# A change to a kernel

A Trainium2 kernel in raw Bass. Each change is traced through the code before it is run; then its result is given, and at the end why.

## The inputs

From the reference program:

~~~python
kernel_name = 'mk_dlrm_tower_d1_rec_r8_c9d72b'
~~~

The reference program's inputs, by name, type and shape:

~~~text
dense_ctx: float32 [1024, 16]
ids: int32 [1024, 39]
tbl_0: float32 [1000, 16]
tbl_1: float32 [1000, 16]
tbl_2: float32 [1250, 16]
tbl_3: float32 [125000, 16]
tbl_4: float32 [12500, 16]
tbl_5: float32 [1000, 16]
tbl_6: float32 [12500, 16]
tbl_7: float32 [1250, 16]
tbl_8: float32 [1000, 16]
tbl_9: float32 [1250, 16]
tbl_10: float32 [1250, 16]
tbl_11: float32 [1000, 16]
tbl_12: float32 [1000, 16]
tbl_13: float32 [125000, 16]
tbl_14: float32 [1000, 16]
tbl_15: float32 [1250, 16]
tbl_16: float32 [125000, 16]
tbl_17: float32 [1000, 16]
tbl_18: float32 [1250, 16]
tbl_19: float32 [125000, 16]
tbl_20: float32 [1000, 16]
tbl_21: float32 [12500, 16]
tbl_22: float32 [1000, 16]
tbl_23: float32 [1250, 16]
tbl_24: float32 [1250, 16]
tbl_25: float32 [12500, 16]
tbl_26: float32 [1250, 16]
tbl_27: float32 [125000, 16]
tbl_28: float32 [125000, 16]
tbl_29: float32 [125000, 16]
tbl_30: float32 [12500, 16]
tbl_31: float32 [1250, 16]
tbl_32: float32 [125000, 16]
tbl_33: float32 [125000, 16]
tbl_34: float32 [1000, 16]
tbl_35: float32 [1000, 16]
tbl_36: float32 [125000, 16]
tbl_37: float32 [1250, 16]
tbl_38: float32 [12500, 16]
W_top1: float32 [272, 512]
b_top1: float32 [512]
W_top2: float32 [512, 256]
b_top2: float32 [256]
W_top3: float32 [256, 1]
L0_rec_w0: float32 [1521, 128]
L0_rec_b0: float32 [128]
L0_rec_w1: float32 [4992, 128]
L0_rec_b1: float32 [128]
L0_rec_w2: float32 [4992, 128]
L0_rec_b2: float32 [128]
~~~

## The kernel

This version passes the check below.

~~~python
from contextlib import ExitStack
import numpy as np
import concourse.bass as bass
from concourse import mybir
ALU = mybir.AluOpType
ACT = mybir.ActivationFunctionType
F32 = mybir.dt.float32
F32R = mybir.dt.float32r
I32 = mybir.dt.int32
P = 128
F = 39
D = 16
S = 128
BATCH = 1024
POINTS = BATCH * D
BLOCK_SAMPLES = P // D
QBLOCKS = 4
QPOINTS = QBLOCKS * P
QUADS = POINTS // QPOINTS
QSAMPLES = QBLOCKS * BLOCK_SAMPLES
SEGQ = 8
SEGMENTS = QUADS // SEGQ
SEGB = SEGQ * QSAMPLES
DISTS = F // 2 + 1
DT = 3
TILES = -(-DISTS // DT)
ROWS = DT * F
LAST_ROWS = (DISTS - (TILES - 1) * DT) * F
GROUPS = 10
GW = 4 * S
FX = F + 1
RING = 5
PARTS = P // F
LROWS = PARTS * F
LOOKUPS = -(-QSAMPLES // PARTS)
H1, H2 = 512, 256
ACT_GROUPS = (0, 2, 4, 5, 7, 9)
DVE_GROUPS = {1: 0, 3: 2, 6: 5, 8: 7}
SLOT = {0: 0, 4: 1, 2: 2, 5: 3, 7: 4, 9: 5}
NA, ND, SLOTS = len(ACT_GROUPS), len(DVE_GROUPS), len(SLOT)
STORED = 16 * 2 * PARTS
CHAIN = 4
LOOKS = (range(0), range(0, 2), range(2, 8), range(8, LOOKUPS))
POOL_SPLIT = ()
DVE_SPLIT = (4, 5, 6)
SPLIT = POOL_SPLIT + DVE_SPLIT
NSPLIT = len(SPLIT)
LATER = ((5,), (6,), (), (), (), (), (), ())
FIRST_LOOKS = 5
EARLY = 5
XD_AHEAD = QBLOCKS
def bass_dlrm_cin_tower(nc, t):
    with ExitStack() as ctx:
        def sb(name, shape, dt=F32):
            return ctx.enter_context(nc.sbuf_tensor(name, shape, dt))
        def psum(name, shape):
            return ctx.enter_context(nc.psum_tensor(name, shape, F32))
        def sem(name):
            return ctx.enter_context(nc.semaphore(name))
        ident = sb("ident", [P, P])
        mask = sb("mask", [P, BLOCK_SAMPLES])
        idx = sb("idx", [LROWS, QUADS * LOOKUPS], I32)
        idx_raw = sb("idx_raw", [LROWS, QUADS * LOOKUPS], I32)
        idx_now = sb("idx_now", [LROWS, LOOKUPS], I32)
        base = sb("base", [LROWS, 1])
        looked = sb("looked", [LROWS, LOOKUPS, D])
        fields = sb("fields", [ROWS, QPOINTS])
        pairs = sb("pairs", [P, TILES, QPOINTS])
        pairs_h = sb("pairs_h", [P, NSPLIT, QPOINTS], F32R)
        pairs_l = sb("pairs_l", [P, NSPLIT, QPOINTS], F32R)
        w0 = sb("w0", [ROWS, TILES, S])
        w0t = sb("w0t", [ROWS, TILES, S])
        w0h = sb("w0h", [ROWS, NSPLIT, S], F32R)
        w0l = sb("w0l", [ROWS, NSPLIT, S], F32R)
        w1h = sb("w1h", [P, F * S], F32R)
        w1l = sb("w1l", [P, F * S], F32R)
        w2 = sb("w2", [P, F, S])
        b0 = sb("b0", [P, 1])
        b2 = sb("b2", [P, 1])
        b2x = sb("b2x", [P, 1])
        x = sb("x", [P, QBLOCKS, FX])
        vh = sb("vh", [P, QPOINTS], F32R)
        vl = sb("vl", [P, QPOINTS], F32R)
        m = sb("m", [P, 2, SLOTS, GW])
        r = sb("r", [P, 2, SLOTS // 2, GW])
        y = sb("y", [P, 2, S])
        xd = sb("xd", [P, XD_AHEAD, FX, BLOCK_SAMPLES])
        g = sb("g", [P, FX, SEGB])
        z1 = sb("z1", [P, BATCH])
        z2 = sb("z2", [P, BATCH])
        bt1 = sb("bt1", [P, H1 // P])
        bt2 = sb("bt2", [P, H2 // P])
        wt3 = sb("wt3", [P, H2 // P])
        w1raw = g[:].rearrange("p i b -> p (i b)")[:, 0:F * S]
        idx_f = r[0:LROWS, 0, 0, 0:QUADS * LOOKUPS]
        wt1 = pairs[:, 0:2, :]
        wt2 = pairs[:, 2:4, :].rearrange("p a (c n) -> p (a c) n", n=H2)
        wt1d = pairs[0:D, 4, :]
        dense = pairs[0:D, 5:7, :]
        hidden = m[:].rearrange("p a c n -> p (a c) n")
        h1 = hidden[:, 0:8, :].rearrange("p (a f) n -> p a f n", a=2)
        h2 = hidden[:, 8:12, :].rearrange("p (a f) n -> p a f n", a=2)
        out_row = r[0:1, 0, 0:2, :]
        pt = psum("pt", [P, RING, GW])
        pv = psum("pv", [P, QPOINTS])
        pg = psum("pg", [P, GW])
        px = psum("px", [P, GW])
        pxt = px[:, 0:QBLOCKS * F].rearrange("p (c i) -> p c i", i=F)
        pz = px[:, SEGB:2 * SEGB]
        idx_in = sem("idx_in")
        consts_in = sem("consts_in")
        w0_in = sem("w0_in")
        w1_in = sem("w1_in")
        w2_in = sem("w2_in")
        mlp_in = sem("mlp_in")
        prep = sem("prep")
        idx_ready = sem("idx_ready")
        w0_ready = sem("w0_ready")
        w0h_ready = sem("w0h_ready")
        w0l_ready = sem("w0l_ready")
        w1h_ready = sem("w1h_ready")
        w1l_ready = sem("w1l_ready")
        b2_ready = sem("b2_ready")
        idx_staged = sem("idx_staged")
        looked_up = sem("looked_up")
        xt_stored = sem("xt_stored")
        fields_in = sem("fields_in")
        pairs_in = [sem(f"pairs_in{i}") for i in range(TILES)]
        pairs_ready = sem("pairs_ready")
        pairs_rounded = sem("pairs_rounded")
        pool_split = sem("pool_split")
        dve_split = sem("dve_split")
        pairs_used = sem("pairs_used")
        xt_turned = sem("xt_turned")
        x_one = sem("x_one")
        x_ready = sem("x_ready")
        vh_ready = sem("vh_ready")
        vl_ready = sem("vl_ready")
        t_ready = sem("t_ready")
        act_scaled = sem("act_scaled")
        dve_scaled = sem("dve_scaled")
        pool_added = sem("pool_added")
        chain = sem("chain")
        xd_ready = sem("xd_ready")
        g_made = sem("g_made")
        g_kept = sem("g_kept")
        l2_done = sem("l2_done")
        z_kept = sem("z_kept")
        z1_kept = sem("z1_kept")
        h_made = sem("h_made")
        h_kept = sem("h_kept")
        out_done = sem("out_done")
        xt_dram = t["xt"]
        block = ctx.enter_context(nc.Block())
        @block.sync
        def _(sp):
            sp.dma_start(idx_raw[:], t["ids"]).then_inc(idx_in, 16)
            sp.dma_start(base[:], t["base"]).then_inc(idx_in, 16)
            sp.dma_start(w0[:], t["w0"]).then_inc(w0_in, 16)
            sp.dma_start(w0t[:], t["w0t"]).then_inc(w0_in, 16)
            sp.dma_start(ident[:], t["ident"]).then_inc(consts_in, 16)
            sp.dma_start(mask[:], t["mask"]).then_inc(consts_in, 16)
            sp.dma_start(b0[:], t["b0"]).then_inc(consts_in, 16)
            sp.dma_start(b2[:], t["b2"]).then_inc(consts_in, 16)
            sp.dma_start(w1raw.rearrange("p (i s) -> p i s", s=S), t["w1"].rearrange("(i j) s -> j i s", j=S)).then_inc(w1_in, 16)
            for half in range(2):
                sp.dma_start(m[:, half, SLOT[GROUPS - 1], 3 * S:4 * S], t["b1"].partition_broadcast(P)).then_inc(consts_in, 16)
            def store(q):
                sp.wait_ge(looked_up, (q + 1) * (16 * LOOKUPS))
                for part in range(PARTS):
                    n = min(LOOKUPS, QSAMPLES - part * LOOKUPS)
                    src = looked[part * F:(part + 1) * F, 0:n, :].rearrange("f c d -> f (c d)")
                    for copy in range(2):
                        dst = xt_dram[copy * F:(copy + 1) * F, bass.ds(q * QPOINTS + part * (LOOKUPS * D), n * D)]
                        sp.dma_start(dst, src).then_inc(xt_stored, 16)
            def rows_of(q, first, step, n):
                return bass.AP(tensor=xt_dram.tensor, offset=q * QPOINTS + first * POINTS,
                               ap=[[step * POINTS, n], [POINTS, F], [1, QPOINTS]])
            def load(q):
                sp.wait_ge(xt_stored, (q + 1) * STORED)
                sp.wait_ge(pairs_ready, q * TILES + 1)
                sp.wait_ge(xt_turned, q + 1)
                sp.dma_start(fields[:], rows_of(q, 0, 0, DT)).then_inc(fields_in, 16)
                for tile in range(TILES):
                    sp.wait_ge(pairs_used, q * TILES + tile + 1)
                    n = DT if tile < TILES - 1 else LAST_ROWS // F
                    sp.dma_start(pairs[0:n * F, tile, :], rows_of(q, tile * DT, 1, n)).then_inc(pairs_in[tile], 16)
            store(0)
            load(0)
            store(1)
            load(1)
            sp.dma_start(w2[:], t["w2"].rearrange("(i j) s -> j i s", j=S)).then_inc(w2_in, 16)
            sp.dma_start(bt1[:], t["bt1"]).then_inc(mlp_in, 16)
            sp.dma_start(bt2[:], t["bt2"]).then_inc(mlp_in, 16)
            sp.dma_start(wt3[:], t["wt3"]).then_inc(mlp_in, 16)
            with sp.Fori(2, QUADS) as q:
                store(q)
                load(q)
            sp.wait_ge(pairs_used, (QUADS + 1) * TILES)
            sp.dma_start(wt1, t["wt1"].rearrange("(c p) n -> p c n", p=P)).then_inc(mlp_in, 16)
            sp.dma_start(wt1d, t["wt1d"]).then_inc(mlp_in, 16)
            sp.dma_start(dense.rearrange("p a n -> p (a n)"), t["dense"]).then_inc(mlp_in, 16)
            sp.dma_start(wt2, t["wt2"].rearrange("(c p) n -> p c n", p=P)).then_inc(mlp_in, 16)
            sp.wait_ge(h_kept, 2 * (H1 + H2) // P + 2)
            sp.dma_start(t["out"], out_row.rearrange("p a n -> p (a n)")).then_inc(out_done, 16)
            sp.wait_ge(out_done, 16)
        @block.gpsimd
        def _(pool):
            pool.sem_inc(pool_added, 4)
            pool.wait_ge(idx_ready, 1)
            def stage(q, first=False):
                if not first:
                    pool.wait_ge(xt_stored, q * STORED)
                nc.gpsimd.tensor_copy(idx_now[:], idx[:, bass.ds(q * LOOKUPS, LOOKUPS)]).then_inc(idx_staged, 1)
            def lookups(which):
                for n in which:
                    nc.gpsimd.indirect_dma_start(
                        out=looked[:, n, :], out_offset=None, in_=t["tables"],
                        in_offset=bass.IndirectOffsetOnAxis(ap=idx_now[:, n:n + 1], axis=0),
                    ).then_inc(looked_up, 16)
            def diagonal(q, c):
                b = q * QBLOCKS + c
                pool.wait_ge(x_ready, q * 2 + (3 if c < 3 else 4))
                pool.wait_ge(g_made, b + 1)
                nc.gpsimd.tensor_tensor(
                    xd[:, c, :, :], x[:, c, :].unsqueeze(2).to_broadcast([P, FX, BLOCK_SAMPLES]),
                    mask[:].unsqueeze(1).to_broadcast([P, FX, BLOCK_SAMPLES]), ALU.mult).then_inc(xd_ready, 1)
            def add(q, c):
                par, b = c % 2, q * QBLOCKS + c
                pool.wait_ge(act_scaled, b * NA + NA + 4)
                pool.wait_ge(dve_scaled, b * ND + ND + 3)
                pool.wait_ge(chain, b * CHAIN + 2)
                nc.gpsimd.tensor_tensor(r[:, par, 0:2, :], m[:, par, 0:2, :], m[:, par, 2:4, :], ALU.add).then_inc(pool_added, 1)
                pool.wait_ge(pool_added, b * 2 + 5)
                nc.gpsimd.tensor_tensor(r[:, par, 0, :], r[:, par, 0, :], r[:, par, 1, :], ALU.add).then_inc(pool_added, 1)
            def split_pairs(q):
                for tile in POOL_SPLIT:
                    j = SPLIT.index(tile)
                    pool.wait_ge(pairs_rounded, (q - 1) * NSPLIT + j + 1)
                    nc.gpsimd.tensor_tensor(pairs_l[0:ROWS, j, :], pairs[0:ROWS, tile, :], pairs_h[0:ROWS, j, :].bitcast(F32),
                                            ALU.subtract).then_inc(pool_split, 1)
            for q in range(3):
                stage(q, first=(q == 0))
                pool.wait_ge(idx_staged, q + 1)
                lookups(range(LOOKUPS if q < 2 else FIRST_LOOKS))
            pool.wait_ge(consts_in, 96)
            pool.wait_ge(x_one, 1)
            def quad(q, look, more=True):
                for c in range(QBLOCKS):
                    diagonal(q, c)
                    if look and c == 1:
                        pool.wait_ge(idx_staged, q + 4)
                    add(q, c)
                    if look and c == 0:
                        stage(q + 3)
                    if look:
                        lookups(LOOKS[c])
                    if more and c == 1:
                        split_pairs(q + 1)
            for c in range(QBLOCKS):
                diagonal(0, c)
                if c == 2:
                    pool.wait_ge(idx_staged, 4)
                add(0, c)
                if c == 0:
                    lookups(range(FIRST_LOOKS, LOOKUPS))
                if c == 1:
                    stage(3)
                if c == 2:
                    lookups(range(LOOKUPS))
                if c == 1:
                    split_pairs(1)
            with pool.Fori(1, QUADS - 3) as q:
                quad(q, True)
            with pool.Fori(QUADS - 3, QUADS - 1) as q:
                quad(q, False)
            quad(QUADS - 1, False, more=False)
        @block.tensor
        def _(pe):
            pe.sem_inc(g_made, XD_AHEAD)
            pe.sem_inc(pairs_used, TILES)
            pe.sem_inc(xt_turned, 1)
            def layer0(q, split, between=None):
                pe.wait_ge(fields_in, (q + 1) * 16)
                pe.wait_ge(x_ready, q * 2 + 2)
                for c in range(QBLOCKS):
                    n = ROWS if c == 0 else F
                    mm = pe.transpose(px[:, c * F:c * F + n], fields[0:n, c * P:(c + 1) * P], ident[0:n, 0:n])
                mm.then_inc(xt_turned, 1)
                pe.wait_ge(vl_ready, q * 2 + 2)
                for tile in range(TILES):
                    if tile == 3 and between:
                        between()
                    rows = ROWS if tile < TILES - 1 else LAST_ROWS
                    whole = pairs[0:rows, tile, :]
                    start, stop = tile == 0, tile == TILES - 1
                    if split and tile in SPLIT:
                        j = SPLIT.index(tile)
                        if tile in POOL_SPLIT:
                            pe.wait_ge(pool_split, (q - 1) * len(POOL_SPLIT) + POOL_SPLIT.index(tile) + 1)
                        else:
                            pe.wait_ge(dve_split, (q - 1) * len(DVE_SPLIT) + DVE_SPLIT.index(tile) + 1)
                        pe.matmul(pv[:, :], w0h[0:rows, j, :], pairs_h[0:rows, j, :], start=start, stop=False)
                        pe.matmul(pv[:, :], w0l[0:rows, j, :], pairs_h[0:rows, j, :], start=False, stop=False)
                        mm = pe.matmul(pv[:, :], w0h[0:rows, j, :], pairs_l[0:rows, j, :], start=False, stop=stop)
                    else:
                        pe.wait_ge(pairs_ready, q * TILES + tile + 2)
                        mm = pe.matmul(pv[:, :], w0[0:rows, tile, :], whole, start=start, stop=stop)
                    mm.then_inc(pairs_used, 1)
            def layer1(q, c, between=None):
                b = q * QBLOCKS + c
                pe.wait_ge(vh_ready, q * 2 + (3 if c < 3 else 4))
                pe.wait_ge(vl_ready, q * 2 + (3 if c < 3 else 4))
                pts = slice(c * P, (c + 1) * P)
                for n in range(GROUPS):
                    if n == RING and between:
                        between()
                    last = (n + RING) % GROUPS
                    before = b if n >= RING else b - 1
                    if last in ACT_GROUPS:
                        pe.wait_ge(act_scaled, before * NA + NA + ACT_GROUPS.index(last) + 1)
                    else:
                        pe.wait_ge(dve_scaled, before * ND + ND + list(DVE_GROUPS).index(last) + 1)
                    cols = slice(n * GW, min((n + 1) * GW, F * S))
                    w = cols.stop - cols.start
                    out = pt[:, n % RING, 0:w]
                    pe.matmul(out, vh[:, pts], w1h[:, cols], start=True, stop=False)
                    pe.matmul(out, vh[:, pts], w1l[:, cols], start=False, stop=False)
                    pe.matmul(out, vl[:, pts], w1h[:, cols], start=False, stop=True).then_inc(t_ready, 1)
            def gram(q, c):
                par, b = c % 2, q * QBLOCKS + c
                pe.wait_ge(chain, b * CHAIN + 3 * CHAIN)
                pe.wait_ge(xd_ready, b + 1)
                pe.wait_ge(g_kept, b + 1)
                pe.matmul(pg[:, 0:FX * BLOCK_SAMPLES], y[:, par, :],
                          xd[:, c, :, :].rearrange("p i b -> p (i b)"), start=True, stop=True).then_inc(g_made, 1)
            def layer2(seg, more):
                pe.wait_ge(w2_in, 16)
                pe.wait_ge(g_kept, (seg + 1) * (SEGQ * QBLOCKS) + 1)
                pe.wait_ge(z_kept, seg + 1)
                if more:
                    pe.wait_ge(x_ready, (seg + 1) * (SEGQ * 2) + 4)
                for i in range(F):
                    mm = pe.matmul(pz, w2[:, i, :], g[:, i, :], start=(i == 0), stop=(i == F - 1))
                mm.then_inc(l2_done, 1)
            def hidden1(half):
                cols = slice(half * 512, (half + 1) * 512)
                for f in range(H1 // P):
                    out = pt[:, f, :]
                    fs = slice(f * P, (f + 1) * P)
                    if half:
                        pe.wait_ge(h_kept, f + 1)
                    pe.matmul(out, wt1[:, 0, fs], z1[:, cols], start=True, stop=False)
                    pe.matmul(out, wt1[:, 1, fs], z2[:, cols], start=False, stop=False)
                    pe.matmul(out, wt1d[:, fs], dense[:, half, :], start=False, stop=True).then_inc(h_made, 1)
            def quad(q, more):
                layer1(q, 2, lambda: gram(q, 0))
                if more:
                    layer0(q + 1, True, lambda: gram(q, 1))
                    layer1(q, 3, lambda: gram(q, 2))
                    layer1(q + 1, 0)
                    layer1(q + 1, 1, lambda: gram(q, 3))
                else:
                    layer1(q, 3, lambda: gram(q, 1))
                    gram(q, 2)
                    pe.wait_ge(mlp_in, 7 * 16)
                    pe.wait_ge(z_kept, SEGMENTS)
                    pe.wait_ge(z1_kept, SEGMENTS - 1)
                    pe.wait_ge(act_scaled, (QUADS * QBLOCKS + 1) * NA)
                    pe.wait_ge(dve_scaled, (QUADS * QBLOCKS + 1) * ND)
                    hidden1(0)
                    gram(q, 3)
            pe.wait_ge(consts_in, 96)
            pe.wait_ge(w0_ready, 1)
            layer0(0, False)
            pe.wait_ge(w1h_ready, 1)
            pe.wait_ge(w1l_ready, 1)
            layer1(0, 0)
            layer1(0, 1)
            pe.wait_ge(w0l_ready, 1)
            with pe.Fori(0, SEGMENTS - 1) as seg:
                with pe.Fori(0, SEGQ) as k:
                    quad(seg * SEGQ + k, True)
                layer2(seg, True)
            with pe.Fori(QUADS - SEGQ, QUADS - 1) as q:
                quad(q, True)
            quad(QUADS - 1, False)
            layer2(SEGMENTS - 1, False)
            pe.wait_ge(z_kept, SEGMENTS + 1)
            pe.wait_ge(z1_kept, SEGMENTS)
            hidden1(1)
            kept = 2 * H1 // P
            for half in range(2):
                for f in range(H2 // P):
                    pe.wait_ge(h_kept, kept)
                    out = pt[:, 2 * half + f, :]
                    for c in range(H1 // P):
                        mm = pe.matmul(out, wt2[:, c, f * P:(f + 1) * P], h1[:, half, c, :],
                                       start=(c == 0), stop=(c == H1 // P - 1))
                    mm.then_inc(h_made, 1)
            kept += 2 * H2 // P
            for half in range(2):
                pe.wait_ge(h_kept, kept)
                out = (pv if half else pg)[0:1, :]
                for c in range(H2 // P):
                    mm = pe.matmul(out, wt3[:, c:c + 1], h2[:, half, c, :], start=(c == 0), stop=(c == H2 // P - 1))
                mm.then_inc(h_made, 1)
        @block.scalar
        def _(act):
            act.sem_inc(act_scaled, NA)
            act.sem_inc(g_kept, 1)
            act.sem_inc(z_kept, 1)
            act.sem_inc(x_ready, 2)
            act.sem_inc(vh_ready, 2)
            act.wait_ge(consts_in, 96)
            nc.scalar.activation(b2x[:], b2[:], ACT.Copy, scale=float(D)).then_inc(b2_ready, 1)
            act.wait_ge(w1_in, 16)
            nc.scalar.activation(w1h[:], w1raw, ACT.Copy).then_inc(w1h_ready, 1)
            act.wait_ge(w0_ready, 1)
            nc.scalar.activation(w0h[:], w0[:, SPLIT[0]:SPLIT[0] + NSPLIT, :], ACT.Copy).then_inc(w0h_ready, 1)
            def keep_x(q, part, first=False):
                blocks = slice(0, 3) if part == 0 else slice(3, 4)
                before = q * QBLOCKS - 1 + part
                act.wait_ge(xt_turned, q + 2)
                if not first:
                    act.wait_ge(dve_scaled, before * ND + ND)
                    act.wait_ge(xd_ready, before)
                    act.wait_ge(act_scaled, before * NA + NA)
                nc.scalar.activation(x[:, blocks, 0:F], pxt[:, blocks, :], ACT.Copy).then_inc(x_ready, 1)
            def keep_v(q, part, first=False):
                pts = slice(0, 3 * P) if part == 0 else slice(3 * P, 4 * P)
                before = q * QBLOCKS - 1 + part
                act.wait_ge(pairs_used, (q + 2) * TILES)
                if not first:
                    act.wait_ge(t_ready, before * GROUPS)
                act.wait_ge(vl_ready, q * 2 + part + 2)
                nc.scalar.activation(vh[:, pts], pv[:, pts], ACT.Identity, bias=b0[:, 0:1]).then_inc(vh_ready, 1)
            def round_pairs(q, tiles):
                for tile in tiles:
                    rows = ROWS if tile < TILES - 1 else LAST_ROWS
                    act.wait_ge(pairs_ready, q * TILES + tile + 2)
                    nc.scalar.activation(pairs_h[0:rows, SPLIT.index(tile), :], pairs[0:rows, tile, :],
                                         ACT.Copy).then_inc(pairs_rounded, 1)
            def scale(q, c, groups=ACT_GROUPS):
                par, b = c % 2, q * QBLOCKS + c
                if 0 in groups:
                    act.wait_ge(x_ready, q * 2 + (3 if c < 3 else 4))
                    act.wait_ge(pool_added, b * 2 + 1)
                    act.wait_ge(chain, b * CHAIN + 1)
                for n in groups:
                    act.wait_ge(t_ready, b * GROUPS + n + 1)
                    fs = range(4 * n, min(4 * n + 4, F))
                    for i in fs:
                        s = slice((i % 4) * S, (i % 4 + 1) * S)
                        ins = nc.scalar.activation(m[:, par, SLOT[n], s], pt[:, n % RING, s], ACT.Copy, scale=x[:, c, i:i + 1])
                    ins.then_inc(act_scaled, 1)
            def keep_g(q, c, k):
                b = q * QBLOCKS + c
                act.wait_ge(g_made, b + XD_AHEAD + 1)
                nc.scalar.activation(g[:, :, bass.ds(k * QSAMPLES + c * BLOCK_SAMPLES, BLOCK_SAMPLES)],
                                     pg[:, 0:FX * BLOCK_SAMPLES].rearrange("p (i b) -> p i b", i=FX),
                                     ACT.Copy).then_inc(g_kept, 1)
            made = [0]
            def keep_hidden(hid, bias, bank, half):
                for f in range(hid.shape[2]):
                    made[0] += 1
                    act.wait_ge(h_made, made[0])
                    nc.scalar.activation(hid[:, half, f, :], pt[:, bank + f, :], ACT.Relu, bias=bias[:, f:f + 1]).then_inc(h_kept, 1)
            def quad(q, k, more, ahead=True):
                scale(q, 2)
                keep_g(q, 0, k)
                if more:
                    round_pairs(q + 1, SPLIT)
                    keep_g(q, 1, k)
                    scale(q, 3, ACT_GROUPS[0:2])
                    keep_x(q + 1, 0)
                    keep_v(q + 1, 0)
                    scale(q, 3, ACT_GROUPS[2:])
                    keep_g(q, 2, k)
                    scale(q + 1, 0)
                    keep_x(q + 1, 1)
                    scale(q + 1, 1)
                    keep_g(q, 3, k)
                    keep_v(q + 1, 1)
                else:
                    scale(q, 3)
                    keep_g(q, 1, k)
                    keep_g(q, 2, k)
                    act.wait_ge(mlp_in, 7 * 16)
                    act.wait_ge(pool_added, QUADS * QBLOCKS * 2 + 2)
                    act.wait_ge(chain, (QUADS * QBLOCKS + 1) * CHAIN)
                    keep_hidden(h1, bt1, 0, 0)
                    keep_g(q, 3, k)
            def keep_z(seg):
                act.wait_ge(g_kept, (seg + 1) * (SEGQ * QBLOCKS) + 1)
                nc.scalar.activation(z1[:, bass.ds(seg * SEGB, SEGB)], g[:, F, :], ACT.Copy).then_inc(z1_kept, 1)
                act.wait_ge(l2_done, seg + 1)
                nc.scalar.activation(z2[:, bass.ds(seg * SEGB, SEGB)], pz, ACT.Identity, bias=b2x[:, 0:1]).then_inc(z_kept, 1)
            act.wait_ge(x_one, 1)
            for part in range(2):
                keep_x(0, part, first=True)
                keep_v(0, part, first=True)
            act.wait_ge(b2_ready, 1)
            scale(0, 0)
            scale(0, 1)
            with act.Fori(0, SEGMENTS - 1) as seg:
                with act.Fori(0, SEGQ) as k:
                    quad(seg * SEGQ + k, k, True)
                keep_z(seg)
            with act.Fori(QUADS - SEGQ, QUADS - 2) as q:
                quad(q, q - (QUADS - SEGQ), True)
            quad(QUADS - 2, SEGQ - 2, True, ahead=False)
            quad(QUADS - 1, SEGQ - 1, False)
            keep_z(SEGMENTS - 1)
            keep_hidden(h1, bt1, 0, 1)
            for half in range(2):
                keep_hidden(h2, bt2, 2 * half, half)
            for half in range(2):
                act.wait_ge(h_made, 2 * (H1 + H2) // P + 1 + half)
                nc.scalar.activation(out_row[:, half, :], (pv if half else pg)[0:1, :], ACT.Copy).then_inc(h_kept, 1)
        @block.vector
        def _(dve):
            dve.sem_inc(dve_scaled, ND)
            dve.sem_inc(chain, 2 * CHAIN)
            dve.sem_inc(pairs_ready, 1)
            dve.sem_inc(vl_ready, 2)
            nc.vector.memset(x[:, :, F:FX], 1.0).then_inc(x_one, 1)
            dve.wait_ge(idx_in, 32)
            nc.vector.tensor_copy(idx_f, idx_raw[:]).then_inc(prep, 1)
            dve.wait_ge(prep, 1)
            nc.vector.tensor_scalar(idx[:], idx_f, base[:, 0:1], None, ALU.add).then_inc(idx_ready, 1)
            dve.wait_ge(w0_in, 32)
            nc.vector.tensor_tensor(w0[:], w0[:], w0t[:], ALU.add).then_inc(w0_ready, 1)
            dve.wait_ge(w1h_ready, 1)
            nc.vector.tensor_tensor(w1l[:], w1raw, w1h[:].bitcast(F32), ALU.subtract).then_inc(w1l_ready, 1)
            dve.wait_ge(w0h_ready, 1)
            nc.vector.tensor_tensor(w0l[:], w0[:, SPLIT[0]:SPLIT[0] + NSPLIT, :], w0h[:].bitcast(F32), ALU.subtract).then_inc(w0l_ready, 1)
            def product(q, tile):
                n = DT if tile < TILES - 1 else LAST_ROWS // F
                dve.wait_ge(fields_in, (q + 1) * 16)
                dve.wait_ge(pairs_in[tile], (q + 1) * 16)
                nc.vector.tensor_tensor(pairs[0:n * F, tile, :], pairs[0:n * F, tile, :], fields[0:n * F, :],
                                        ALU.mult).then_inc(pairs_ready, 1)
            def split_pairs(q):
                for tile in DVE_SPLIT:
                    rows = ROWS if tile < TILES - 1 else LAST_ROWS
                    j = SPLIT.index(tile)
                    dve.wait_ge(pairs_rounded, (q - 1) * NSPLIT + j + 1)
                    nc.vector.tensor_tensor(pairs_l[0:rows, j, :], pairs[0:rows, tile, :], pairs_h[0:rows, j, :].bitcast(F32),
                                            ALU.subtract).then_inc(dve_split, 1)
            def split_v(q, part):
                pts = slice(0, 3 * P) if part == 0 else slice(3 * P, 4 * P)
                dve.wait_ge(vh_ready, q * 2 + part + 3)
                nc.vector.scalar_tensor_tensor(out=vl[:, pts], in0=pv[:, pts], scalar=b0[:, 0:1], in1=vh[:, pts].bitcast(F32),
                                               op0=ALU.add, op1=ALU.subtract).then_inc(vl_ready, 1)
            def scale(q, c, j):
                par, b = c % 2, q * QBLOCKS + c
                n, onto = list(DVE_GROUPS.items())[j]
                if j == 0:
                    dve.wait_ge(x_ready, q * 2 + (3 if c < 3 else 4))
                dve.wait_ge(act_scaled, b * NA + NA + ACT_GROUPS.index(onto) + 1)
                dve.wait_ge(t_ready, b * GROUPS + n + 1)
                for i in range(4):
                    s = slice(i * S, (i + 1) * S)
                    ins = nc.vector.scalar_tensor_tensor(
                        out=m[:, par, SLOT[onto], s], in0=pt[:, n % RING, s], scalar=x[:, c, 4 * n + i:4 * n + i + 1],
                        in1=m[:, par, SLOT[onto], s], op0=ALU.mult, op1=ALU.add)
                ins.then_inc(dve_scaled, 1)
            def add(q, c, step):
                par, b = c % 2, q * QBLOCKS + c
                rr = r[:, par, :, :]
                if step == 0:
                    dve.wait_ge(act_scaled, b * NA + 2 * NA)
                    dve.wait_ge(dve_scaled, b * ND + 2 * ND)
                    out, a, o = rr[:, 2, :], m[:, par, 4, :], m[:, par, 5, :]
                elif step == 1:
                    dve.wait_ge(pool_added, b * 2 + 6)
                    dve.wait_ge(chain, b * CHAIN + 2 * CHAIN + step)
                    out, a, o = rr[:, 2, :], rr[:, 2, :], rr[:, 0, :]
                else:
                    dve.wait_ge(chain, b * CHAIN + 2 * CHAIN + step)
                if step == 2:
                    out, a, o = rr[:, 2, 0:2 * S], rr[:, 2, 0:2 * S], rr[:, 2, 2 * S:4 * S]
                if step == 3:
                    dve.wait_ge(g_made, b + XD_AHEAD - 1)
                    out, a, o = y[:, par, :], rr[:, 2, 0:S], rr[:, 2, S:2 * S]
                nc.vector.tensor_tensor(out, a, o, ALU.add).then_inc(chain, 1)
            def scale_and_add(q, c, q_before, c_before):
                for j in range(ND):
                    scale(q, c, j)
                    add(q_before, c_before, j)
            def quad(q, more, products):
                scale_and_add(q, 2, q, 1)
                if more:
                    split_pairs(q + 1)
                    for step in range(max(CHAIN, EARLY)):
                        if step < CHAIN:
                            add(q, 2, step)
                        if step < EARLY and products:
                            product(q + 2, step)
                    for j in range(ND):
                        scale(q, 3, j)
                        if j == 1:
                            split_v(q + 1, 0)
                        if products:
                            for tile in LATER[j]:
                                product(q + 2, tile)
                    for j in range(ND):
                        scale(q + 1, 0, j)
                        add(q, 3, j)
                        if products:
                            for tile in LATER[ND + j]:
                                product(q + 2, tile)
                    scale_and_add(q + 1, 1, q + 1, 0)
                    split_v(q + 1, 1)
                else:
                    scale_and_add(q, 3, q, 2)
                    for step in range(CHAIN):
                        add(q, 3, step)
            for tile in range(TILES):
                product(0, tile)
            split_v(0, 0)
            split_v(0, 1)
            dve.wait_ge(consts_in, 96)
            for j in range(ND):
                scale(0, 0, j)
            for j in range(ND):
                scale(0, 1, j)
                add(0, 0, j)
                product(1, j)
            for tile in range(ND, TILES):
                product(1, tile)
            with dve.Fori(0, QUADS - 2) as q:
                quad(q, True, True)
            quad(QUADS - 2, True, False)
            quad(QUADS - 1, False, False)
def _pair_rows():
    direct = -np.ones((DT, F, TILES), np.int64)
    swapped = direct.copy()
    for k in range(DISTS):
        tile, kk = divmod(k, DT)
        for i in range(F):
            j = (i + k) % F
            direct[kk, i, tile] = i * F + j
            if k:
                swapped[kk, i, tile] = j * F + i
    return direct.reshape(ROWS, TILES), swapped.reshape(ROWS, TILES)
def kernel(**inputs):
    import concourse.bacc as _bacc
    from concourse.bass_utils import run_bass_kernel_spmd as _run
    def at(name):
        return np.asarray(inputs[name])
    tables = [at(f"tbl_{f}") for f in range(F)]
    starts = np.cumsum([0] + [tb.shape[0] for tb in tables[:-1]])
    assert starts[-1] + tables[-1].shape[0] < 1 << 24
    w0 = at("L0_rec_w0")
    w0x = np.concatenate([w0, np.zeros((1, S), w0.dtype)])
    direct, swapped = _pair_rows()
    ids = np.zeros((QUADS, PARTS * LOOKUPS, F), np.int32)
    ids[:, 0:QSAMPLES] = at("ids").reshape(QUADS, QSAMPLES, F)
    ids = ids.reshape(QUADS, PARTS, LOOKUPS, F).transpose(1, 3, 0, 2)
    arrays = {
        "tables": np.concatenate(tables),
        "ids": ids.reshape(LROWS, QUADS * LOOKUPS),
        "base": np.tile(starts, PARTS).astype(np.float32).reshape(LROWS, 1),
        "ident": np.eye(P, dtype=np.float32),
        "mask": np.repeat(np.eye(BLOCK_SAMPLES, dtype=np.float32), D, axis=0),
        "w0": w0x[direct],
        "w0t": w0x[swapped],
        "w1": at("L0_rec_w1"),
        "w2": at("L0_rec_w2"),
        "b0": at("L0_rec_b0").reshape(S, 1),
        "b1": at("L0_rec_b1").reshape(S),
        "b2": at("L0_rec_b2").reshape(S, 1),
        "dense": at("dense_ctx").T,
        "wt1": at("W_top1")[0:2 * S],
        "wt1d": at("W_top1")[2 * S:],
        "wt2": at("W_top2"),
        "wt3": at("W_top3").reshape(H2 // P, P).T,
        "bt1": at("b_top1").reshape(H1 // P, P).T,
        "bt2": at("b_top2").reshape(H2 // P, P).T,
    }
    arrays = {k: np.ascontiguousarray(a) for k, a in arrays.items()}
    nc = _bacc.Bacc("TRN2", target_bir_lowering=False, num_devices=1)
    t = {k: nc.dram_tensor(k + "_dram", a.shape, mybir.dt.from_np(a.dtype), kind="ExternalInput").ap()
         for k, a in arrays.items()}
    t["out"] = nc.dram_tensor("out_dram", (1, BATCH), F32, kind="ExternalOutput").ap()
    t["xt"] = nc.dram_tensor("xt_dram", (2 * F, POINTS), F32, kind="Internal").ap()
    bass_dlrm_cin_tower(nc, t)
    res = _run(nc, [{k + "_dram": a for k, a in arrays.items()}], core_ids=[0])
    return res.results[0]["out_dram"].reshape(BATCH, 1)
~~~

## The check

Each version is built for the chip and then run in the instruction-level simulator with its race detector on. The run must end, and the outputs must be finite and agree with the reference within bounds. A version can fail by a data race, a semaphore race, a deadlock, NaN or inf, wrong values, a read of memory that it has not written, or a refusal by the build. The simulator fills memory that was never written with NaN and refuses most reads of bytes that still belong to an earlier tile.

## Change 1, to the kernel above

~~~diff
--- before.py
+++ after.py
@@ -64,6 +64,7 @@
         idx_now = sb("idx_now", [LROWS, LOOKUPS], I32)
         base = sb("base", [LROWS, 1])
         looked = sb("looked", [LROWS, LOOKUPS, D])
+        looked1 = sb("looked1", [LROWS, LOOKUPS, D])
         fields = sb("fields", [ROWS, QPOINTS])
         pairs = sb("pairs", [P, TILES, QPOINTS])
         pairs_h = sb("pairs_h", [P, NSPLIT, QPOINTS], F32R)
@@ -123,6 +124,7 @@
         b2_ready = sem("b2_ready")
         idx_staged = sem("idx_staged")
         looked_up = sem("looked_up")
+        looked1_up = sem("looked1_up")
         xt_stored = sem("xt_stored")
         fields_in = sem("fields_in")
         pairs_in = [sem(f"pairs_in{i}") for i in range(TILES)]
@@ -165,8 +167,8 @@
             sp.dma_start(w1raw.rearrange("p (i s) -> p i s", s=S), t["w1"].rearrange("(i j) s -> j i s", j=S)).then_inc(w1_in, 16)
             for half in range(2):
                 sp.dma_start(m[:, half, SLOT[GROUPS - 1], 3 * S:4 * S], t["b1"].partition_broadcast(P)).then_inc(consts_in, 16)
-            def store(q):
-                sp.wait_ge(looked_up, (q + 1) * (16 * LOOKUPS))
+            def store(q, looked, landed, before):
+                sp.wait_ge(landed, (before + 1) * (16 * LOOKUPS))
                 for part in range(PARTS):
                     n = min(LOOKUPS, QSAMPLES - part * LOOKUPS)
                     src = looked[part * F:(part + 1) * F, 0:n, :].rearrange("f c d -> f (c d)")
@@ -185,16 +187,16 @@
                     sp.wait_ge(pairs_used, q * TILES + tile + 1)
                     n = DT if tile < TILES - 1 else LAST_ROWS // F
                     sp.dma_start(pairs[0:n * F, tile, :], rows_of(q, tile * DT, 1, n)).then_inc(pairs_in[tile], 16)
-            store(0)
+            store(0, looked, looked_up, 0)
             load(0)
-            store(1)
+            store(1, looked1, looked1_up, 0)
             load(1)
             sp.dma_start(w2[:], t["w2"].rearrange("(i j) s -> j i s", j=S)).then_inc(w2_in, 16)
             sp.dma_start(bt1[:], t["bt1"]).then_inc(mlp_in, 16)
             sp.dma_start(bt2[:], t["bt2"]).then_inc(mlp_in, 16)
             sp.dma_start(wt3[:], t["wt3"]).then_inc(mlp_in, 16)
             with sp.Fori(2, QUADS) as q:
-                store(q)
+                store(q, looked, looked_up, q - 1)
                 load(q)
             sp.wait_ge(pairs_used, (QUADS + 1) * TILES)
             sp.dma_start(wt1, t["wt1"].rearrange("(c p) n -> p c n", p=P)).then_inc(mlp_in, 16)
@@ -208,16 +210,15 @@
         def _(pool):
             pool.sem_inc(pool_added, 4)
             pool.wait_ge(idx_ready, 1)
-            def stage(q, first=False):
-                if not first:
-                    pool.wait_ge(xt_stored, q * STORED)
+            def stage(q):
+                pool.wait_ge(xt_stored, q * STORED)
                 nc.gpsimd.tensor_copy(idx_now[:], idx[:, bass.ds(q * LOOKUPS, LOOKUPS)]).then_inc(idx_staged, 1)
-            def lookups(which):
+            def lookups(which, rows=idx_now, looked=looked, landed=looked_up):
                 for n in which:
                     nc.gpsimd.indirect_dma_start(
                         out=looked[:, n, :], out_offset=None, in_=t["tables"],
-                        in_offset=bass.IndirectOffsetOnAxis(ap=idx_now[:, n:n + 1], axis=0),
-                    ).then_inc(looked_up, 16)
+                        in_offset=bass.IndirectOffsetOnAxis(ap=rows[:, n:n + 1], axis=0),
+                    ).then_inc(landed, 16)
             def diagonal(q, c):
                 b = q * QBLOCKS + c
                 pool.wait_ge(x_ready, q * 2 + (3 if c < 3 else 4))
@@ -239,17 +240,18 @@
                     pool.wait_ge(pairs_rounded, (q - 1) * NSPLIT + j + 1)
                     nc.gpsimd.tensor_tensor(pairs_l[0:ROWS, j, :], pairs[0:ROWS, tile, :], pairs_h[0:ROWS, j, :].bitcast(F32),
                                             ALU.subtract).then_inc(pool_split, 1)
-            for q in range(3):
-                stage(q, first=(q == 0))
-                pool.wait_ge(idx_staged, q + 1)
-                lookups(range(LOOKUPS if q < 2 else FIRST_LOOKS))
+            lookups(range(LOOKUPS), idx[:, 0:LOOKUPS])
+            lookups(range(LOOKUPS), idx[:, LOOKUPS:2 * LOOKUPS], looked1, looked1_up)
+            quad2 = idx[:, 2 * LOOKUPS:3 * LOOKUPS]
+            pool.wait_ge(xt_stored, STORED)
+            lookups(range(FIRST_LOOKS), quad2)
             pool.wait_ge(consts_in, 96)
             pool.wait_ge(x_one, 1)
             def quad(q, look, more=True):
                 for c in range(QBLOCKS):
                     diagonal(q, c)
                     if look and c == 1:
-                        pool.wait_ge(idx_staged, q + 4)
+                        pool.wait_ge(idx_staged, q + 1)
                     add(q, c)
                     if look and c == 0:
                         stage(q + 3)
@@ -260,10 +262,10 @@
             for c in range(QBLOCKS):
                 diagonal(0, c)
                 if c == 2:
-                    pool.wait_ge(idx_staged, 4)
+                    pool.wait_ge(idx_staged, 1)
                 add(0, c)
                 if c == 0:
-                    lookups(range(FIRST_LOOKS, LOOKUPS))
+                    lookups(range(FIRST_LOOKS, LOOKUPS), quad2)
                 if c == 1:
                     stage(3)
                 if c == 2:
@@ -624,12 +626,12 @@
             dve.wait_ge(consts_in, 96)
             for j in range(ND):
                 scale(0, 0, j)
+                product(1, j)
             for j in range(ND):
                 scale(0, 1, j)
                 add(0, 0, j)
-                product(1, j)
-            for tile in range(ND, TILES):
-                product(1, tile)
+                if ND + j < TILES:
+                    product(1, ND + j)
             with dve.Fori(0, QUADS - 2) as q:
                 quad(q, True, True)
             quad(QUADS - 2, True, False)
~~~

### Trace

1. Hunks, in order.
 - `looked1`: new SBUF tensor, [117, 11, 16] fp32.
 - `looked1_up`: new semaphore.
 - `store`: takes a buffer, a semaphore and a count index.
 - Store calls: q=0 uses `looked`, q=1 uses `looked1`, q>=2 uses `looked` with `q - 1`.
 - `stage`: loses its `first` case. `lookups` gains index source, destination and semaphore.
 - Pool prologue: quads 0, 1 and 2 index straight from `idx`, and one wait on `xt_stored` remains.
 - `idx_staged` waits drop by 3.
 - DVE prologue: `product(1, 0..3)` move into the `scale(0, 0, j)` loop, and 4..6 into the next.

2. Constants: PARTS = 3, LROWS = 117, LOOKUPS = 11, TILES = 7, QUADS = 32, ND = 4, STORED = 96. One quad's lookups add 176.

3. Space. Bytes per partition: the weights w1h, w1l and w2 take 59904, g 40960, m 24576, pairs 14336, pairs_h and pairs_l 12288, r 12288, w0/w0t/w0h/w0l 10240, z1 and z2 8192, xd 5120, vh and vl 4096. Then idx and idx_raw take 2816, fields 2048, y 1024, looked 704, x 640, ident 512, and small tensors about 130. With 704 for `looked1` the sum is about 199900 to 200600, against the roughly 208 KiB (212992 bytes) that the Trainium skill's SBUF page gives as usable. The margin is over 12000 bytes. Named semaphores number about 55.

4. Names. `def lookups(which, rows=idx_now, looked=looked, landed=looked_up)` evaluates its defaults in a scope where `looked` is only a free variable, so they bind. In the SP block `looked` is a parameter of `store` alone, so the call sites read the outer tensor. `rows[:, n:n + 1]` works on the handle `idx_now` and on the slice `idx[:, 0:LOOKUPS]`. Each is a [117, 1] int32 column in SBUF with partitions in dim 0; only row pitch (352 words) and start differ, and the start is 4-byte aligned.

5. Are the index bytes written before the first lookup? DVE's `tensor_scalar(idx[:], ...)` increments `idx_ready` on completion, and Pool executes `pool.wait_ge(idx_ready, 1)` before any lookup. Nothing writes `idx` later. Quads 0, 1 and 2 take columns 0..10, 11..21 and 22..32, the columns `stage(q)` would have copied.

6. `looked_up`, first trips. Quad 0's 11 lookups give 176, and `store(0, looked, looked_up, 0)` waits for 176. Could quad 2's lookups fill part of that count? They follow `pool.wait_ge(xt_stored, STORED)`, which needs all six DMAs of store(0), themselves issued after the 176 wait. Quad 1 increments only `looked1_up`, so it cannot interfere; `store(1, ...)` waits for exactly its 176.

7. Can store(1) help the 96 be reached early? SP runs `load(0)` between the stores, and that waits `xt_stored` >= 96 before store(1) is issued. The 96 therefore comes from store(0) alone. This also settles the overwrite of `looked` by quad 2: store(0)'s reads are complete. Store(1) reads `looked1`, which nobody rewrites, so Pool no longer needs 192.

8. Later trips. store(2) waits (1 + 1) * 176 = 352: quad 0 plus quad 2, five lookups early and six at c == 0. store(3) waits 528 and store(31) 5456, which is 31 quads on this semaphore. Quad 3's lookups come after `stage(3)` waited `xt_stored` >= 288, which includes store(2); so no increment beyond 352 precedes store(2)'s wait. SP's `load(q)` wait at (q + 1) * 96 separates each store from the next throughout the loop.

9. `idx_staged` and `idx_now`. The first stage is stage(3), giving 1 at c == 1, and c == 2 waits 1. In the loop at q = 1, stage(4) gives 2 and the wait at c == 1 is q + 1 = 2. At q = 14 it is 15 against 15; at q = 28, stage(31) gives 29 and the wait is 29. Does stage(4) overwrite `idx_now` under live lookups? It waits for 384, hence store(3), hence all of quad 3's lookups. The first read of `idx_now` follows the wait for its first copy, so Pool-to-Pool visibility is covered by a semaphore.

10. Are the looked buffers fully written? Both receive all n in 0..10 on 117 partitions, and the stores read at most those slices.

11. DVE move: could `product(1, 0)` after `scale(0, 0, 0)` close a cycle? It waits `fields_in` >= 32 and `pairs_in[0]` >= 32, both from load(1). load(1) waits `xt_stored` >= 192 (store(1), fed by Pool lookups ahead of every Pool compute wait), `pairs_ready` >= 8 (all of `product(0, *)`, earlier on DVE), `xt_turned` >= 2 and `pairs_used` up to 14. The last two come from `layer0(0, False)`, which PE finishes before layer1. Its vl_ready, x_ready and pairs_used waits stand on initial increments. No edge needs a DVE scale following the product.

12. Pool's `add(0, 0)` needs `dve_scaled` >= 7, so `scale(0, 0, 2)`, now behind products 0 and 1 of quad 1. Those depend on no Pool add and not on quad 2's tail lookups: SP reaches store(2) only after load(1). After that, `stage(3)` needs store(2), which needs the tail lookups issued at c == 0. The order is satisfiable. PE stalls on ring banks until DVE resumes, but load(1) does not wait on layer1.

13. Order of `pairs_ready`. The first loop makes tiles 0..3, the second `ND + j` = 4, 5, 6, and j = 3 is excluded by 7 < 7. The increments stay in tile order, so PE's wait for tile 0 at 9 and ACT's wait for tile 4 at 13 still name the right product. Every product precedes DVE's `quad(0, ...)`, whose `split_pairs(1)` needs ACT's rounding.

14. Do the earlier products overwrite anything live? Each tile was reloaded only after `pairs_used` showed PE's use, and `fields` only after all quad 0 products and the transposes. load(2) waits `pairs_ready` >= 15, all fourteen products, and `pairs_used` >= 15 + tile. The counts on `pairs_in` cannot run ahead. Moved neighbours touch `m`, `r` and `y`, disjoint from `pairs`, and every add keeps its `chain` waits.

15. Descriptor volume: two quads may now be queued, 22 gathers of 117 rows, about 2574 pairs. The 16 KiB rings over 16 partitions hold 16384 descriptors of 16 bytes each, so the debugging page's carveout warning is not reached.

16. Weighing. Every recounted wait matches its increments, and arithmetic is unchanged in value. The riskiest new access is quad 2's gather into `looked` before store(1) has finished; `pool.wait_ge(xt_stored, STORED)`, with load(0)'s wait keeping store(1) out of the count, closes it. The forecast is a pass.

Verdict before the run: it passes the check (chance of passing: 91 in 100).

### Result

The version passed the check.

## Why change 1 passed

A near version failed with a semaphore race:

~~~text
SemaphoreRace: SP (I-64) waits for semaphore $115 looked_up >= 176, which can be met by Pool (I-233) (incremented it to 16), Pool (I-236) (incremented it to 32), Pool (I-239) (incremented it to 48), Pool (I-242) (incremented it to 64), Pool (I-245) (incremented it to 80), Pool (I-248) (incremented it to 96), Pool (I-251) (incremented it to 112), Pool (I-254) (incremented it to 128), Pool (I-257) (incremented it to 144), Pool (I-260) (incremented it to 160), Pool (I-263) (incremented it to 176) and also by Pool (I-266) (incremented it to 192), Pool (I-269) (incremented it to 208), Pool (I-272) (incremented it to 224), Pool (I-275) (incremented it to 240), Pool (I-278) (incremented it to 256), [cut]
~~~

From that version to this one:

~~~diff
--- before.py
+++ after.py
@@ -125,4 +125,5 @@
         idx_staged = sem("idx_staged")
         looked_up = sem("looked_up")
+        looked1_up = sem("looked1_up")
         xt_stored = sem("xt_stored")
         fields_in = sem("fields_in")
@@ -167,6 +168,6 @@
             for half in range(2):
                 sp.dma_start(m[:, half, SLOT[GROUPS - 1], 3 * S:4 * S], t["b1"].partition_broadcast(P)).then_inc(consts_in, 16)
-            def store(q, looked=looked):
-                sp.wait_ge(looked_up, (q + 1) * (16 * LOOKUPS))
+            def store(q, looked, landed, before):
+                sp.wait_ge(landed, (before + 1) * (16 * LOOKUPS))
                 for part in range(PARTS):
                     n = min(LOOKUPS, QSAMPLES - part * LOOKUPS)
@@ -187,7 +188,7 @@
                     n = DT if tile < TILES - 1 else LAST_ROWS // F
                     sp.dma_start(pairs[0:n * F, tile, :], rows_of(q, tile * DT, 1, n)).then_inc(pairs_in[tile], 16)
-            store(0)
+            store(0, looked, looked_up, 0)
             load(0)
-            store(1, looked1)
+            store(1, looked1, looked1_up, 0)
             load(1)
             sp.dma_start(w2[:], t["w2"].rearrange("(i j) s -> j i s", j=S)).then_inc(w2_in, 16)
@@ -196,5 +197,5 @@
             sp.dma_start(wt3[:], t["wt3"]).then_inc(mlp_in, 16)
             with sp.Fori(2, QUADS) as q:
-                store(q)
+                store(q, looked, looked_up, q - 1)
                 load(q)
             sp.wait_ge(pairs_used, (QUADS + 1) * TILES)
@@ -213,10 +214,10 @@
                 pool.wait_ge(xt_stored, q * STORED)
                 nc.gpsimd.tensor_copy(idx_now[:], idx[:, bass.ds(q * LOOKUPS, LOOKUPS)]).then_inc(idx_staged, 1)
-            def lookups(which, rows=idx_now, looked=looked):
+            def lookups(which, rows=idx_now, looked=looked, landed=looked_up):
                 for n in which:
                     nc.gpsimd.indirect_dma_start(
                         out=looked[:, n, :], out_offset=None, in_=t["tables"],
                         in_offset=bass.IndirectOffsetOnAxis(ap=rows[:, n:n + 1], axis=0),
-                    ).then_inc(looked_up, 16)
+                    ).then_inc(landed, 16)
             def diagonal(q, c):
                 b = q * QBLOCKS + c
@@ -241,5 +242,5 @@
                                             ALU.subtract).then_inc(pool_split, 1)
             lookups(range(LOOKUPS), idx[:, 0:LOOKUPS])
-            lookups(range(LOOKUPS), idx[:, LOOKUPS:2 * LOOKUPS], looked1)
+            lookups(range(LOOKUPS), idx[:, LOOKUPS:2 * LOOKUPS], looked1, looked1_up)
             quad2 = idx[:, 2 * LOOKUPS:3 * LOOKUPS]
             pool.wait_ge(xt_stored, STORED)
~~~

The riskiest point is the count that releases `store(0)`. Pool now issues the gathers of quads 0 and 1 back to back, with no `xt_stored` wait between them. Each quad adds 11 × 16 = 176.

In the near version both quads incremented `looked_up`. The message shows SP's wait for 176 met by I-233 to I-263 and "also by Pool (I-266)" and later ones. These are likely quad 0's eleven gathers, then quad 1's. The separate buffer `looked1` did not help, because the count could not say whose gathers had landed.

This version passes `looked1, looked1_up` to quad 1's lookups and to `store(1, looked1, looked1_up, 0)`. The later stores use `q - 1`, so `store(2)` waits for 352: quads 0 and 2.

Quad 2 also uses `looked_up`, but `pool.wait_ge(xt_stored, STORED)` holds it until `store(0)` has finished. That 96 comes from `store(0)` alone, because `load(0)` waits for it before `store(1)` is issued.

The deciding rule is the message's: no other increments may be able to meet a wait, unless they are ordered after the wait or after the increments that it counts. The Trainium skill's DMA page gives the chip reason: DMAs in flight that share a semaphore can fill each other's count before the data lands. The near version's effect on a chip was not run.

The trace in hindsight. The forecast was right. Steps 6 and 7 decided it: quad 1 increments only `looked1_up`, and quad 2 stays behind the 96 of `store(0)`. Step 8 carried the counts on to 352, 528 and 5456, which recount correctly.

Step 11 is false where it says "Its vl_ready, x_ready and pairs_used waits stand on initial increments". `layer0` has no `pairs_used` wait. Its tile waits in the unsplit case are `pairs_ready` >= 2 to 8, met by the seven `product(0, tile)`. The conclusion stands, since those precede the moved products on DVE.

Step 3's "about 55" semaphores recounts to 50.

The pass settles, for the simulator, the doubts over deadlock from the moved products and over the lowered `idx_staged` waits. Step 15's descriptor volume on a chip stays not run.

To carry over. When a second buffer lets two batches of gathers be in flight together, check that each batch's completions go to a semaphore of its own, or that a wait keeps the later batch out of the earlier count, and then recount every later threshold.
